# A change to a kernel

A Trainium2 kernel in raw Bass. Each change is traced through the code before it is run; then its result is given, and at the end why.

## The inputs

From the reference program:

~~~python
kernel_name = 'mk_macaron_d1_jaxref_r4_5df440'
~~~

The reference program's inputs, by name, type and shape:

~~~text
L0_attn_x: float32 [1, 4096, 256]
L0_attn_wq: float32 [256, 256]
L0_attn_bq: float32 [256]
L0_attn_wk: float32 [256, 256]
L0_attn_bk: float32 [256]
L0_attn_wv: float32 [256, 256]
L0_attn_bv: float32 [256]
L0_attn_wo: float32 [256, 256]
L0_attn_bo: float32 [256]
L0_ffn_wqkv: float32 [2, 256, 1536]
L0_ffn_q_scale: float32 [2, 64]
L0_ffn_k_scale: float32 [2, 64]
L0_ffn_wo: float32 [2, 512, 256]
L0_ffn_ln_g: float32 [2, 256]
L0_ffn_ln_b: float32 [2, 256]
L0_ffn_w1: float32 [2, 256, 1364]
L0_ffn_b1: float32 [2, 1364]
L0_ffn_w2: float32 [2, 682, 256]
L0_ffn_b2: float32 [2, 256]
~~~

## The kernel

This version passes the check below. Parts that the changes do not touch are left out, as marked.

~~~python
from collections import namedtuple
from contextlib import ExitStack
import numpy as np
import concourse.bass as bass
from concourse import mybir
F32 = mybir.dt.float32
BF16 = mybir.dt.bfloat16
ALU = mybir.AluOpType
ACT = mybir.ActivationFunctionType
AX = mybir.AxisListType
P = 128
D = 256
KC = D // P
S = 4096
NT = S // P
DEPTH = 2
WH = 8
WD = 64
# ... lines 19 to 21 left out
NH = 16
HD = D // NH
GT = 4
NG = NT // GT
GW = GT * P
# ... lines 27 to 30 left out
def tile_at(pair, before, odd, ahead=0):
    p, slot = pair + (odd + ahead) // 2, (odd + ahead) % 2
    return Tile(2 * p + slot, 2 * (p + before) + slot, slot, p + before)
def exists(pair, odd, ahead):
    return not isinstance(pair, int) or 0 <= 2 * pair + odd + ahead < NT
def pass_gate(eng, sem, semaphore, value):
    eng.wait_ge(semaphore, value)
    eng.sem_inc(sem.gates_passed, 1)
# ... lines 39 to 46 left out
def window_attention(nc, m, sem, before):
    with ExitStack() as ctx:
        def sb(name, shape, dt=F32):
            return ctx.enter_context(nc.sbuf_tensor(name + m.tag, shape, dt))
        def ps(name, shape, dt=F32):
            return ctx.enter_context(nc.psum_tensor(name + m.tag, shape, dt))
        X, h = m.X, sb("h", [P, 2, D])
# ... lines 54 to 65 left out
        scores = sb("scores", [P, WH, 2 * P])
        smax = sb("smax", [P, 2, WH])
        nbias = sb("nbias", [P, 2, WH])
        probs = sb("probs", [P, 2, WH, 2 * P])
# ... lines 70 to 83 left out
        def _(sp):
# ... lines 85 to 87 left out
            def load(pair, odd):
                a = tile_at(pair, before, odd)
                if exists(pair, odd, -2):
                    sp.wait_ge(sem.hT_made, a.count - 1)
                    sp.wait_ge(sem.rope_made, a.count - 1)
                nc.sync.dma_start(h[:, a.slot, 0:P], X[:, a.place, 0:P]).then_inc(sem.h_in[a.slot], 16)
                nc.sync.dma_start(h[1:P, a.slot, P:D], X[0:P - 1, a.place, P:D]).then_inc(sem.h_in[a.slot], 16)
                last = m.zeros[0:1, 0:P] if not exists(pair, odd, -1) else X[P - 1:P, a.place - 1, P:D]
# ... lines 96 to 99 left out
            with sp.Fori(1, NT // 2) as pair:
# ... lines 101 to 105 left out
        def _(pe):
            def step(pair, odd):
# ... lines 108 to 110 left out
                if is_cur:
                    pe.wait_ge(sem.qk_rotated, cur.count + 1)
                    for c, slot in ((0, QT), (1, KT)):
                        if is_prv:
                            pe.wait_ge(sem.masked, WH * prv.count + 4 + 2 * c)
                        for j in range(WH // 2):
                            mm = nc.tensor.transpose(ring[:, slot, j * P:(j + 1) * P], qk[:, c, j * P:(j + 1) * P], m.ident[:])
                        mm.then_inc(sem.qkT_made, 1)
                if is_nxt2:
# ... lines 120 to 122 left out
                    elif is_nxt:
                        pe.wait_ge(sem.hT_copied, nxt.count + 1)
                    for c in range(KC):
                        mm = nc.tensor.transpose(ring[:, HT, c * P:(c + 1) * P], h[:, nxt2.slot, c * P:(c + 1) * P], m.ident[:])
                    mm.then_inc(sem.hT_made, 1)
                if is_prv:
                    for n in range(4):
# ... lines 130 to 136 left out
                        for i in range(2):
                            for b in range(2):
                                mm = nc.tensor.transpose(ring[:, PT[n], (2 * i + b) * P:(2 * i + b + 1) * P],
                                                         probs[:, prv.slot, HEAD_ORDER[2 * n + i], b * P:(b + 1) * P], m.ident[:])
                        mm.then_inc(sem.pT_made, 1)
                if is_cur:
# ... lines 143 to 146 left out
                    for half in range(2):
                        if is_prv:
                            pe.wait_ge(sem.pT_copied, 4 * prv.count + 2 * half + 2)
                        for n in range(4):
                            head = 4 * half + n
                            row = WD * (head % 2)
                            mm = nc.tensor.matmul(ring[:, SC[2 * half + n % 2], (n // 2) * 2 * P:(n // 2 + 1) * 2 * P],
# ... lines 154 to 178 left out
                if is_prv:
# ... lines 180 to 182 left out
                    for j in range(INNER // P):
                        mm = nc.tensor.transpose(out_ps[:, j * P:(j + 1) * P], o[:, j * P:(j + 1) * P], m.ident[:])
# ... lines 185 to 199 left out
        def _(act):
            def step(pair, odd):
                cur, nxt, nxt2, prv = (tile_at(pair, before, odd, k) for k in (0, 1, 2, -1))
                is_cur, is_nxt, is_nxt2, is_prv = (exists(pair, odd, k) for k in (0, 1, 2, -1))
                if is_cur:
                    act.wait_ge(sem.qkT_made, 2 * cur.count + 1)
                    nc.scalar.copy(qT[:], ring[:, QT].rearrange("p (j t) -> p j t", t=P)).then_inc(sem.qkT_copied, 1)
                    act.wait_ge(sem.qkT_made, 2 * cur.count + 2)
                    nc.scalar.copy(kT[:, :, cur.slot], ring[:, KT].rearrange("p (j t) -> p j t", t=P)).then_inc(sem.qkT_copied, 1)
                if is_nxt2:
                    act.wait_ge(sem.hT_made, nxt2.count + 1)
                    nc.scalar.copy(hT[:, nxt2.slot], ring[:, HT, 0:D].rearrange("p (c t) -> p c t", t=P)).then_inc(sem.hT_copied, 1)
                if is_prv:
                    for n in range(4):
                        act.wait_ge(sem.pT_made, 4 * prv.count + n + 1)
                        a = HEAD_ORDER[2 * n]
                        nc.scalar.copy(probsT[:, a:a + 3:2], ring[:, PT[n]].rearrange("p (i b t) -> p i b t", i=2, b=2)).then_inc(sem.pT_copied, 1)
                if is_cur:
                    for n, head in enumerate(HEAD_ORDER):
                        if n % 4 == 0:
                            act.wait_ge(sem.nbias_made, 2 * cur.count + n // 4 + 1)
                        nc.scalar.activation(probs[:, cur.slot, head], scores[:, head], ACT.Exp,
# ... lines 222 to 231 left out
        def _(dve):
            def step(pair, odd):
                cur, nxt, nxt2, prv = (tile_at(pair, before, odd, k) for k in (0, 1, 2, -1))
                is_cur, is_nxt, is_nxt2, is_prv = (exists(pair, odd, k) for k in (0, 1, 2, -1))
                if is_cur:
                    mask = m.mask_first if not is_prv else m.masks[:, cur.slot]
                    for n, head in enumerate(HEAD_ORDER):
                        if n % 2 == 0:
                            pass_gate(dve, sem, sem.scores_made, 4 * cur.count + n // 2 + 1)
                        c = n % 2
                        nc.vector.tensor_tensor_reduce(out=scores[:, head], in0=ring[:, SC[n // 2], c * 2 * P:(c + 1) * 2 * P], in1=mask,
                                                       scale=1.0, scalar=-3e38, op0=ALU.add, op1=ALU.max,
# ... lines 244 to 262 left out
                if is_nxt:
# ... lines 264 to 277 left out
                    nc.vector.tensor_reduce(ssq[:, nxt.slot], squares[:].rearrange("p c (h d) -> p (c h) d", d=WD), AX.X, ALU.add).then_inc(sem.ssq_made, 1)
                if is_prv:
                    dve.wait_ge(sem.out_made, prv.count + 1)
                    nc.vector.tensor_tensor(X[:, prv.place], X[:, prv.place], out_ps[:, 0:D], ALU.add).then_inc(sem.x_added, 1)
            stepped(dve, step, -2, NT)
        @block.gpsimd
        def _(pool):
# ... lines 285 to 290 left out
            def step(pair, odd):
# ... lines 292 to 298 left out
                pass_gate(pool, sem, sem.ssq_made, nxt.count + 1)
# ... lines 300 to 304 left out
                nc.gpsimd.tensor_tensor(turned[:, 1], turned[:, 1], crossed[:, 1], ALU.add).then_inc(sem.k_turned, 1)
                nc.gpsimd.tensor_tensor(qk[:, 0], turned[:, 0], crossed[:, 0], ALU.add)
# ... lines 307 to 313 left out
def mlp(nc, m, sem, before):
    widths = [min(P, HID - c * P) for c in range(NC)]
    with ExitStack() as ctx:
        def sb(name, shape, dt=F32):
            return ctx.enter_context(nc.sbuf_tensor(name + m.tag, shape, dt))
        def ps(name, shape, dt=F32):
            return ctx.enter_context(nc.psum_tensor(name + m.tag, shape, dt))
        X, h = m.X, sb("mh", [P, GT, D])
# ... lines 322 to 326 left out
        hT = sb("mhT", [P, KC, GW])
        gate = sb("gate", [P, 2, GW])
        u = sb("u", [P, NC, GW])
        xb = sb("xb", [P, GT, D])
        turn_ps = ps("turn_ps", [P, 2, 4, P])
        ag_ps = ps("ag_ps", [P, 2, 2, GW])
        y_ps = ps("y_ps", [P, 2, 512])
        block = ctx.enter_context(nc.Block())
        def groups(eng, body):
            with eng.Fori(0, NG - 1) as g:
                body(g, before + g, True)
            body(NG - 1, before + NG - 1, False)
        @block.sync
        def _(sp):
            def load(g, count, first):
                if not first:
                    sp.wait_ge(sem.ln_applied, GT * count)
                nc.sync.dma_start(h[:, :, 0:P], X[:, bass.ds(g * GT, GT), 0:P]).then_inc(sem.mh_in, 16)
                nc.sync.dma_start(h[1:P, :, P:D], X[0:P - 1, bass.ds(g * GT, GT), P:D]).then_inc(sem.mh_in, 16)
                before_group = m.zeros[0:1, 0:P] if first else X[P - 1:P, g * GT - 1, P:D]
                nc.sync.dma_start(h[0:1, 0, P:D], before_group).then_inc(sem.mh_in, 16)
                nc.sync.dma_start(h[0:1, 1:GT, P:D], X[P - 1:P, bass.ds(g * GT, GT - 1), P:D]).then_inc(sem.mh_in, 16)
            load(0, before, True)
            with sp.Fori(1, NG) as g:
                load(g, before + g, False)
        @block.tensor
        def _(pe):
            def turn(count):
                for t in range(GT):
# ... lines 356 to 358 left out
                    for c in range(KC):
                        mm = nc.tensor.transpose(turn_ps[:, t % 2, c], hn[:, t, c * P:(c + 1) * P], m.ident[:])
# ... lines 361 to 363 left out
            def body(g, count, more):
                pe.wait_ge(sem.mhT_copied, GT * count + GT)
                for c, w in enumerate(widths):
                    if c >= 2:
                        pe.wait_ge(sem.u_made, NC * count + c - 1)
                    for half in range(2):
                        for k in range(KC):
                            mm = nc.tensor.matmul(ag_ps[0:w, c % 2, half], m.w1[:, k, half * HID + c * P:half * HID + c * P + w],
                                                  hT[:, k], start=(k == 0), stop=(k == KC - 1))
                    mm.then_inc(sem.ag_made, 1)
                if more:
# ... lines 375 to 386 left out
        def _(act):
            act.wait_ge(sem.w_mlp_in, m.w_mlp_count(before))
            def body(g, count, more):
# ... lines 390 to 396 left out
        def _(dve):
            def layernorm(count):
# ... lines 399 to 401 left out
                for t in range(GT):
                    pass_gate(dve, sem, sem.stats_made, GT * count + t + 1)
# ... lines 404 to 407 left out
            def hidden(c, w, count):
                dve.wait_ge(sem.gelu_made, NC * count + c + 1)
                nc.vector.scalar_tensor_tensor(out=u[0:w, c], in0=ag_ps[0:w, c % 2, 0], scalar=m.b1[0:w, 0, c:c + 1],
                                               in1=gate[0:w, c % 2], op0=ALU.add, op1=ALU.mult).then_inc(sem.u_made, 1)
            def copy_turned(t, count):
                dve.wait_ge(sem.mhT_made, GT * count + t + 1)
                for k in range(KC):
                    mm = nc.vector.tensor_scalar(hT[:, k, t * P:(t + 1) * P], turn_ps[:, t % 2, k],
                                                 m.ln[:, 0, k:k + 1], m.ln[:, 1, k:k + 1], ALU.mult, ALU.add)
                mm.then_inc(sem.mhT_copied, 1)
            dve.wait_ge(sem.w_mlp_in, m.w_mlp_count(before))
            layernorm(before)
            for t in range(GT):
                copy_turned(t, before)
            def body(g, count, more):
                for c, w in enumerate(widths):
                    if c == 2 and more:
                        layernorm(count + 1)
                    if c == 0 and not isinstance(count, int) or c == 0 and count > before:
                        dve.wait_ge(sem.y_made, GT * count)
                    hidden(c, w, count)
                if more:
                    for t in range(GT):
                        copy_turned(t, count + 1)
                for t in range(GT):
# ... lines 433 to 435 left out
                    nc.vector.tensor_tensor(X[:, g * GT + t], xb[:, t], y_ps[:, t % 2, 0:D], ALU.add).then_inc(sem.mx_added, 1)
            groups(dve, body)
        @block.gpsimd
        def _(pool):
            def rstds(count):
                pass_gate(pool, sem, sem.mv_made, GT * count + GT)
                nc.gpsimd.tensor_scalar(shifted_var[:], mv[:, :, 1], EPS, None, ALU.add).then_inc(sem.eps_added, 1)
# ... lines 443 to 446 left out
            def body(g, count, more):
                if not isinstance(count, int) or count > before:
                    pool.wait_ge(sem.mx_added, GT * count)
                nc.gpsimd.tensor_tensor(xb[:], X[:, bass.ds(g * GT, GT)], m.b2[:].unsqueeze(1).broadcast_to([P, GT, D]), ALU.add).then_inc(sem.xb_made, 1)
                if more:
# ... lines 452 to 455 left out
def rejoin(nc, m, sem, base, scale, store, normalise):
    X = m.X
    with ExitStack() as ctx:
        def sb(name, shape, dt=F32):
            return ctx.enter_context(nc.sbuf_tensor(name + m.tag, shape, dt))
# ... lines 461 to 469 left out
        def chunk(dram, q):
            return dram.rearrange("(t p) d -> p t d", p=P)[:, q * CT:(q + 1) * CT]
        block = ctx.enter_context(nc.Block())
        @block.sync
        def _(sp):
            for q in range(NQ if base is not None else 0):
                if scale is None:
                    nc.sync.dma_start(X[:, q * CT:(q + 1) * CT], chunk(base, q)).then_inc(base_in[q], 16)
                    continue
                if q >= 2:
                    sp.wait_ge(joined, q - 1)
                nc.sync.dma_start(part[:, q % 2], chunk(base, q)).then_inc(base_in[q], 16)
        @block.scalar
        def _(act):
            if store is not None:
                for q in range(NQ):
                    act.wait_ge(joined, q + 1)
                    nc.scalar.dma_start(chunk(store, q), X[:, q * CT:(q + 1) * CT]).then_inc(stored[q], 16)
# ... lines 488 to 490 left out
        def _(dve):
            if scale is not None:
                for q in range(NQ):
                    dve.wait_ge(base_in[q], 16)
                    x = X[:, q * CT:(q + 1) * CT].rearrange("p t d -> p (t d)")
                    nc.vector.scalar_tensor_tensor(out=x, in0=x, scalar=scale, in1=part[:, q % 2].rearrange("p t d -> p (t d)"),
                                                   op0=ALU.mult, op1=ALU.add).then_inc(joined, 1)
            if normalise:
                for q in range(NQ):
                    if scale is None and base is not None:
                        dve.wait_ge(base_in[q], 16)
                    elif scale is not None:
# ... lines 503 to 505 left out
                    for t in range(CT):
                        nc.vector.bn_stats(stats[:, t], X[:, q * CT + t]).then_inc(stats_made, 1)
# ... lines 508 to 511 left out
                    for t in range(CT):
                        nc.vector.tensor_scalar(X[:, q * CT + t], X[:, q * CT + t], mv[:, t, 0:1], rstd[:, t:t + 1],
                                                ALU.subtract, ALU.mult)
        @block.gpsimd
        def _(pool):
            if normalise:
                for q in range(NQ):
                    pool.wait_ge(mv_made, CT * (q + 1))
                    nc.gpsimd.tensor_scalar(shifted_var[:], mv[:, :, 1], EPS, None, ALU.add).then_inc(eps_added, 1)
                    pool.wait_ge(eps_added, q + 1)
                    nc.gpsimd.tensor_tensor(rstd[:], shifted_var[:], m.minus_half[:, 0:CT], ALU.pow).then_inc(rstd_made, 1)
def project_heads(nc, m, sem):
    X = m.X
    with ExitStack() as ctx:
        def sb(name, shape, dt=F32):
            return ctx.enter_context(nc.sbuf_tensor(name, shape, dt))
        def ps(name, shape, dt=F32):
            return ctx.enter_context(nc.psum_tensor(name, shape, dt))
        names = """c_w_in c_xT_made c_xT_copied qk_summed v_summed v_biased qk_biased turned_made crossed_made rot_made high_made
            rest_made mid_made parts_made partsT_made partsT_copied""".split()
# ... lines 532 to 538 left out
        tab = sb("c_tab", [P, 2, 2, 2, HD])
# ... lines 540 to 553 left out
        def _(sp):
            nc.sync.dma_start(w[:], m.cwqkv_dram).then_inc(w_in, 16)
            nc.sync.dma_start(bias[:], m.cbias_dram.partition_broadcast(P)).then_inc(w_in, 16)
            def load(pair, odd):
                a = tile_at(pair, 0, odd)
                if exists(pair, odd, -2):
                    sp.wait_ge(xT_made, a.count - 1)
                    sp.wait_ge(crossed_made, a.count - 1)
                    sp.wait_ge(turned_made, a.count - 1)
                nc.sync.dma_start(x[:, a.slot], X[:, a.place]).then_inc(tile_in[a.slot], 16)
                nc.sync.dma_start(tab[:, a.slot], m.crope_dram[a.place]).then_inc(tile_in[a.slot], 16)
            def store(pair, odd):
                a = tile_at(pair, 0, odd)
                sp.wait_ge(partsT_copied, 2 * a.count + 2)
# ... lines 568 to 571 left out
            with sp.Fori(2, NT // 2) as pair:
# ... lines 573 to 577 left out
            for slot in range(2):
                sp.wait_ge(parts_out[slot], 16 * (NT // 2))
        @block.tensor
        def _(pe):
            def step(pair, odd):
                if exists(pair, odd, 1):
# ... lines 584 to 587 left out
                    for c in range(KC):
                        mm = nc.tensor.transpose(xT_ps[:, c * P:(c + 1) * P], x[:, a.slot, c * P:(c + 1) * P], m.ident[:])
# ... lines 590 to 604 left out
                if exists(pair, odd, -2):
                    a = tile_at(pair, 0, odd, -2)
                    pe.wait_ge(parts_made, a.count + 1)
                    for qk in range(2):
                        if exists(pair, odd, -3):
                            pe.wait_ge(partsT_copied, 2 * a.count)
                        for n in range(6):
                            mm = nc.tensor.transpose(partsT_ps[:, qk, n], parts[:, a.slot, qk, n // 2, (n % 2) * P:(n % 2 + 1) * P], m.identb[:])
# ... lines 613 to 615 left out
        def _(act):
            def step(pair, odd):
                if exists(pair, odd, 1):
                    a = tile_at(pair, 0, odd, 1)
                    act.wait_ge(xT_made, a.count + 1)
                    nc.scalar.copy(xT[:, a.slot], xT_ps[:, 0:D].rearrange("p (c t) -> p c t", t=P)).then_inc(xT_copied, 1)
                if exists(pair, odd, -1):
                    a = tile_at(pair, 0, odd, -1)
                    act.wait_ge(rot_made, a.count + 1)
                    if exists(pair, odd, -3):
                        act.wait_ge(partsT_made, 2 * a.count - 2)
                    nc.scalar.copy(parts[:, a.slot, :, 0], rot[:, a.slot]).then_inc(high_made, 1)
                    act.wait_ge(rest_made, a.count + 1)
                    nc.scalar.copy(parts[:, a.slot, :, 1], rest[:, a.slot]).then_inc(mid_made, 1)
                if exists(pair, odd, -2):
                    a = tile_at(pair, 0, odd, -2)
                    if exists(pair, odd, -4):
                        act.wait_ge(parts_out[a.slot], 16 * a.turn)
                    for qk in range(2):
                        act.wait_ge(partsT_made, 2 * a.count + 1 + qk)
                        nc.scalar.copy(partsT[:, a.slot, 6 * qk:6 * qk + 6], partsT_ps[:, qk, 0:6]).then_inc(partsT_copied, 1)
            stepped(act, step, -1, NT + 1)
        @block.vector
        def _(dve):
            dve.wait_ge(w_in, 32)
            def step(pair, odd):
                if exists(pair, odd, 0):
                    a = tile_at(pair, 0, odd)
                    dve.wait_ge(qk_summed, a.count + 1)
                    if exists(pair, odd, -2):
                        dve.wait_ge(crossed_made, a.count - 1)
                    nc.vector.tensor_tensor(qkb[:, a.slot].rearrange("p c n -> p (c n)"), qk_ps[:], bias[:, 0:2 * D], ALU.add).then_inc(qk_biased, 1)
                    pass_gate(dve, sem, v_summed, a.count + 1)
                    nc.vector.tensor_tensor(m.V[:, a.place, :, 0:HD], v_ps[:, 0:D].rearrange("p (h d) -> p h d", d=HD),
                                            bias[:, 2 * D:3 * D].rearrange("p (h d) -> p h d", d=HD), ALU.add).then_inc(v_biased, 1)
                    if exists(pair, odd, -2):
                        dve.wait_ge(rot_made, a.count - 1)
                    dve.wait_ge(tile_in[a.slot], 32 * a.turn + 32)
                    dve.wait_ge(qk_biased, a.count + 1)
                    nc.vector.tensor_tensor(turned[:, a.slot].rearrange("p c (h d) -> p c h d", d=HD),
                                            qkb[:, a.slot].rearrange("p c (h d) -> p c h d", d=HD),
                                            tab[:, a.slot, :, 0].unsqueeze(2).broadcast_to([P, 2, NH, HD]), ALU.mult).then_inc(turned_made, 1)
                if exists(pair, odd, -1):
                    a = tile_at(pair, 0, odd, -1)
                    dve.wait_ge(high_made, a.count + 1)
                    nc.vector.tensor_tensor(rest[:, a.slot], rot[:, a.slot], parts[:, a.slot, :, 0], ALU.subtract).then_inc(rest_made, 1)
                    dve.wait_ge(mid_made, a.count + 1)
                    nc.vector.tensor_tensor(parts[:, a.slot, :, 2], rest[:, a.slot], parts[:, a.slot, :, 1], ALU.subtract).then_inc(parts_made, 1)
            stepped(dve, step, -1, NT + 1)
        @block.gpsimd
        def _(pool):
            nc.gpsimd.memset(m.V[:, :, :, HD:HD + 1], 1.0)
            def step(pair, odd):
                if not exists(pair, odd, 0):
                    return
                a = tile_at(pair, 0, odd)
                pool.wait_ge(tile_in[a.slot], 32 * a.turn + 32)
                pool.wait_ge(qk_biased, a.count + 1)
                if exists(pair, odd, -2):
                    pool.wait_ge(rot_made, a.count - 1)
                pairs = lambda t: t.rearrange("p c (n two) -> p c n two", two=2)
                for c in range(2):
                    for e in range(2):
                        mm = nc.gpsimd.tensor_tensor(
                            crossed[:, a.slot, c].rearrange("p (h n two) -> p h n two", two=2, h=NH)[:, :, :, e],
                            qkb[:, a.slot, c].rearrange("p (h n two) -> p h n two", two=2, h=NH)[:, :, :, 1 - e],
                            tab[:, a.slot, c, 1].rearrange("p (n two) -> p n two", two=2)[:, :, e].unsqueeze(1).broadcast_to([P, NH, HD // 2]), ALU.mult)
                mm.then_inc(crossed_made, 1)
                pool.wait_ge(crossed_made, a.count + 1)
                pool.wait_ge(turned_made, a.count + 1)
                if exists(pair, odd, -2):
                    pool.wait_ge(parts_made, a.count - 1)
                nc.gpsimd.tensor_tensor(rot[:, a.slot], turned[:, a.slot], crossed[:, a.slot], ALU.add).then_inc(rot_made, 1)
            stepped(pool, step, -1, NT + 1)
Q_PARTS = [0, 0, 0, 1, 1, 2]
K_PARTS = [0, 1, 2, 0, 1, 0]
# ... lines 692 to 719 stand in the diff
        max_parts = sb("d_max_parts", [P, 3, NT], BF16)
        maxT = sb("d_maxT", [3 * NT, P], BF16)
        st = ps("d_st", [P, 2, 2, GW])
        s_ps = ps("d_s", [P, 2, GW])
        o_ps = ps("d_o", [P, 2, 512])
        block = ctx.enter_context(nc.Block())
        def heads(eng, body):
            with eng.Fori(0, NH // 2 - 1) as pair:
                for b in range(2):
                    body(2 * pair + b, b, True)
            body(NH - 2, 0, True)
            body(NH - 1, 1, False)
        @block.sync
        def _(sp):
            def load(h, b):
                for n, part in enumerate(Q_PARTS):
                    nc.sync.dma_start(q[n * HD:(n + 1) * HD, b], m.parts_dram[part, bass.ds(h * HD, HD)]).then_inc(stack_in[b], 16)
                for n, part in enumerate(K_PARTS):
                    nc.sync.dma_start(k[n * HD:(n + 1) * HD, b], m.parts_dram[3 + part, bass.ds(h * HD, HD)]).then_inc(stack_in[b], 16)
            def max_rows(h, b):
                sp.wait_ge(maxT_copied, h + 1)
                nc.sync.dma_start(m.max_dram.rearrange("a (t c) -> (a t) c", c=P), maxT[:]).then_inc(max_row_in, 16)
                sp.wait_ge(max_row_in, 16 * h + 16)
                nc.sync.dma_start(q[SROWS:MROWS, b], m.max_dram).then_inc(max_in, 16)
            load(0, 0)
            load(1, 1)
            max_rows(0, 0)
            def body(h, b, more):
# ... lines 748 to 779 stand in the diff
                if n == 0:
                    pe.wait_ge(max_in, 16 * h + 16)
                pe.wait_ge(exp_made, FREE_ST + len(PAIRS) * h + n - 1)
                for j in range(2):
                    diagonal = j0 >= GT * g
                    mm = nc.tensor.matmul(st[:, n % 2, j, col:GW], k[0:MROWS, b, (j0 + j) * P:(j0 + j + 1) * P],
                                          q[0:MROWS, b, g * GW + col:(g + 1) * GW], start=True, stop=not diagonal)
                    if diagonal:
# ... lines 788 to 842 stand in the diff
                dve.wait_ge(max_made, 4 * h + 2)
                nc.vector.tensor_tensor(max_rest[:], neg_max[:], max_parts[:, 0], ALU.subtract).then_inc(max_made, 1)
                dve.wait_ge(max_made, 4 * h + 3)
# ... lines 846 to 891 stand in the diff
    with ExitStack() as ctx:
        def sb(name, shape, dt=F32):
            return ctx.enter_context(nc.sbuf_tensor(name, shape, dt))
        def ps(name, shape, dt=F32):
            return ctx.enter_context(nc.psum_tensor(name, shape, dt))
        names = "e_w_in recip_made o_made oT_made oT_copied y_made base_made joined".split()
        w_in, recip_made, o_made, oT_made, oT_copied, y_made, base_made, joined = (ctx.enter_context(nc.semaphore("e_" + n)) for n in names)
        mid_in, late_out = ([ctx.enter_context(nc.semaphore(f"e_{n}{i}")) for i in range(2)] for n in ("mid_in", "late_out"))
        w = sb("e_w", [P, KC, D])
        bias = sb("e_bias", [P, D])
        recip = sb("e_recip", [P, 2, NH])
        o = sb("e_o", [P, 2, D])
        oT = sb("e_oT", [P, 2, KC, P])
        mid = sb("e_mid", [P, 2, D])
        base = sb("e_base", [P, 2, D])
        late = sb("e_late", [P, 2, D])
        oT_ps = ps("e_oT_ps", [P, 2, 512])
        y_ps = ps("e_y_ps", [P, 2, 512])
        block = ctx.enter_context(nc.Block())
        @block.sync
        def _(sp):
            nc.sync.dma_start(w[:], m.cwo_dram).then_inc(w_in, 16)
            nc.sync.dma_start(bias[:], m.cbo_dram.partition_broadcast(P)).then_inc(w_in, 16)
            def load(pair, odd):
                a = tile_at(pair, 0, odd)
                if exists(pair, odd, -2):
                    sp.wait_ge(base_made, a.count - 1)
                nc.sync.dma_start(mid[:, a.slot], m.mid_dram[bass.ts(a.place, P)]).then_inc(mid_in[a.slot], 16)
            for s in range(2):
                load(s // 2, s % 2)
            with sp.Fori(1, NT // 2) as pair:
                for odd in range(2):
                    load(pair, odd)
        @block.tensor
        def _(pe):
            def step(pair, odd):
                if exists(pair, odd, 0):
                    a = tile_at(pair, 0, odd)
                    pe.wait_ge(o_made, a.count + 1)
                    if exists(pair, odd, -2):
                        pe.wait_ge(oT_copied, a.count - 1)
                    for c in range(KC):
                        mm = nc.tensor.transpose(oT_ps[:, a.slot, c * P:(c + 1) * P], o[:, a.slot, c * P:(c + 1) * P], m.ident[:])
                    mm.then_inc(oT_made, 1)
                if exists(pair, odd, -1):
                    a = tile_at(pair, 0, odd, -1)
                    pe.wait_ge(oT_copied, a.count + 1)
                    if exists(pair, odd, -3):
                        pe.wait_ge(joined, a.count - 1)
                    else:
                        pe.wait_ge(w_in, 32)
                    for c in range(KC):
                        mm = nc.tensor.matmul(y_ps[:, a.slot, 0:D], oT[:, a.slot, c], w[:, c], start=(c == 0), stop=(c == KC - 1))
                    mm.then_inc(y_made, 1)
            stepped(pe, step, 0, NT)
        @block.scalar
        def _(act):
            def step(pair, odd):
                if exists(pair, odd, 0):
                    a = tile_at(pair, 0, odd)
                    act.wait_ge(oT_made, a.count + 1)
                    if exists(pair, odd, -2):
                        act.wait_ge(y_made, a.count - 1)
                    nc.scalar.copy(oT[:, a.slot], oT_ps[:, a.slot, 0:D].rearrange("p (c t) -> p c t", t=P)).then_inc(oT_copied, 1)
                if exists(pair, odd, -1):
                    a = tile_at(pair, 0, odd, -1)
                    act.wait_ge(joined, a.count + 1)
                    nc.scalar.dma_start(m.late_dram[bass.ts(a.place, P)], late[:, a.slot]).then_inc(late_out[a.slot], 16)
            stepped(act, step, 0, NT)
            for slot in range(2):
                act.wait_ge(late_out[slot], 16 * (NT // 2))
        @block.vector
        def _(dve):
            def step(pair, odd):
                if exists(pair, odd, 0):
                    a = tile_at(pair, 0, odd)
                    nc.vector.reciprocal(recip[:, a.slot], m.O[:, a.place, :, HD]).then_inc(recip_made, 1)
                    pass_gate(dve, sem, recip_made, a.count + 1)
                    if exists(pair, odd, -2):
                        pass_gate(dve, sem, oT_made, a.count - 1)
                    nc.vector.tensor_tensor(o[:, a.slot].rearrange("p (h d) -> p h d", d=HD), m.O[:, a.place, :, 0:HD],
                                            recip[:, a.slot].unsqueeze(2).broadcast_to([P, NH, HD]), ALU.mult).then_inc(o_made, 1)
                if exists(pair, odd, -1):
# ... lines 975 to 979 left out
                    nc.vector.tensor_tensor(late[:, a.slot], base[:, a.slot], y_ps[:, a.slot, 0:D], ALU.add).then_inc(joined, 1)
                    pass_gate(dve, sem, joined, a.count + 1)
                    nc.vector.tensor_copy(X[:, a.place], late[:, a.slot])
            stepped(dve, step, 0, NT)
        @block.gpsimd
        def _(pool):
            pool.wait_ge(w_in, 32)
            def step(pair, odd):
                if exists(pair, odd, 0):
# ... lines 989 to 992 left out
                    nc.gpsimd.tensor_tensor(base[:, a.slot], mid[:, a.slot], bias[:], ALU.add).then_inc(base_made, 1)
            stepped(pool, step, 0, NT)
ATTENTION_SEMS = """h_in:2 rope_in:2 w_attn_in rope_made hT_made hT_copied qkT_made qkT_copied pT_made pT_copied
    scores_made masked nbias_made probs_made rsum_made o_summed o_made oT_made oT_copied out_made x_added
    qk_made v_made v_copied squared qk_read ssq_made ssq_kept rnorm_made k_turned qk_rotated window_cleared""".split()
MLP_SEMS = """mh_in w_mlp_in stats_made mv_made eps_added rstd_made ln_applied mhT_made mhT_copied ag_made gelu_made
    u_made y_made xb_made mx_added""".split()
# ... lines 1000 to 1008 left out
def window_tables():
    half = np.arange(0, WD, 2, dtype=np.float32)
    inv = (np.float32(1.0) / np.float32(10000.0) ** (half / np.float32(WD))).astype(np.float32)
    t = np.arange(S, dtype=np.float32)
    freqs = t[:, None] * inv[None, :]
    base = (half + np.float32(0.4 * WD)) / np.float32(1.4 * WD)
# ... lines 1015 to 1022 left out
def build(nc, a, out, stage=99):
    with ExitStack() as ctx:
        m, made = Memory(), {}
        def sb(name, shape, dt=F32):
            return ctx.enter_context(nc.sbuf_tensor(name, shape, dt))
        for name in ATTENTION_SEMS + MLP_SEMS + ["consts_in", "gates_passed"]:
            name, _, n = name.partition(":")
            each = [ctx.enter_context(nc.semaphore(name + (str(i) if n else ""))) for i in range(int(n or 1))]
            made[name] = each if n else each[0]
        sem = namedtuple("Semaphores", made)(**made)
        m.X = sb("X", [P, NT, D])
        m.ident = sb("ident", [P, P])
        m.identb = sb("identb", [P, P], BF16)
# ... lines 1036 to 1069 left out
        m.half = lambda h, b: (h - b) // 2
        m.w_mlp_count = lambda before: before * (16 * 6 // NG) + 96
        m.w_attn_count = lambda before: before * (48 // (NT // 2)) + 48
        with nc.Block() as block:
            @block.sync
            def _(sp):
                nc.sync.dma_start(m.ident[:], a["ident"]).then_inc(sem.consts_in, 16)
                nc.sync.dma_start(m.masks[:], a["masks"]).then_inc(sem.consts_in, 16)
                nc.sync.dma_start(m.identb[:], a["identb"]).then_inc(sem.consts_in, 16)
                nc.sync.dma_start(m.cmask[:], a["cmask"]).then_inc(sem.consts_in, 16)
                sp.wait_ge(sem.consts_in, 64)
            @block.gpsimd
            def _(pool):
                nc.gpsimd.memset(m.zeros[:], 0.0)
                nc.gpsimd.memset(m.minus_half[:], -0.5)
        def stack(call):
            with nc.Fori(0, DEPTH) as layer:
# ... lines 1087 to 1089 left out
                mlp(nc, m, sem, (call * DEPTH + layer) * NG)
# ... lines 1091 to 1095 left out
        with nc.sbuf_tensor("V", [P, NT, NH, HD + 1], F32) as m.V:
            project_heads(nc, m, sem)
            with nc.sbuf_tensor("O", [P, NT, NH, HD + 1], F32) as m.O:
# ... lines 1099 to 1105 left out
def causal_tables():
    dim = np.arange(HD // 2, dtype=np.float32)
    div = np.exp((np.float32(2.0) * dim / np.float32(HD) * np.float32(np.log(10000.0))).astype(np.float32)).astype(np.float32)
    theta = (np.arange(S, dtype=np.float32)[:, None] / div[None, :]).astype(np.float32).astype(np.float64)
    cos = np.repeat(np.cos(theta), 2, -1)
    sin = np.stack([-np.sin(theta), np.sin(theta)], -1).reshape(S, HD)
    both = np.stack([cos, sin], 1)
    tables = np.stack([both * HD ** -0.5, both], 1)
    return np.ascontiguousarray(tables.reshape(NT, P, 2, 2, HD).astype(np.float32))
# ... lines 1115 to 1118 left out
def arrays(i):
# ... lines 1120 to 1126 left out
    return {
# ... lines 1128 to 1132 left out
        "crope": causal_tables(), "cmask": causal_masks(), "identb": np.eye(P, dtype=mybir.dt.np(BF16)),
        "rope": window_tables(), "masks": window_masks(), "ident": np.eye(P, dtype=np.float32),
    }
def kernel(**inputs):
# ... lines 1137 to 1139 left out
    laid_out = arrays({name: np.asarray(v) for name, v in inputs.items()})
    tensors = {name: nc.dram_tensor(f"in_{name}_dram", v.shape, mybir.dt.from_np(v.dtype), kind="ExternalInput").ap()
               for name, v in laid_out.items()}
    out = nc.dram_tensor("out_dram", [S, D], F32, kind="ExternalOutput").ap()
    build(nc, tensors, out)
    result = run_bass_kernel_spmd(nc, [{f"in_{name}_dram": v for name, v in laid_out.items()}], core_ids=[0])
    return result.results[0]["out_dram"].reshape(1, S, D)
~~~

## The check

Each version is built for the chip and then run in the instruction-level simulator with its race detector on. The run must end, and the outputs must be finite and agree with the reference within bounds. A version can fail by a data race, a semaphore race, a deadlock, NaN or inf, wrong values, a read of memory that it has not written, or a refusal by the build. The simulator fills memory that was never written with NaN and refuses most reads of bytes that still belong to an earlier tile.

## Change 1, to the kernel above

~~~diff
--- before.py
+++ after.py
@@ -692,28 +692,45 @@
 SROWS = len(Q_PARTS) * HD
 MROWS = SROWS + 3
 PAIRS = [(g, j) for g in range(NG) for j in range(0, GT * (g + 1), 2)]
+NQUAD = len(PAIRS) // 2
+GROUP_END = {(g + 1) * (g + 2) // 2 - 1: g for g in range(NG)}
 CHUNKS = [(t, c) for t in range(NT) for c in range(t // GT + 1)]
-LEAD, TRAIL = 5, 5
-FILL = [[] for _ in PAIRS]
-for _i in range(len(CHUNKS)):
-    FILL[LEAD + _i * (len(PAIRS) - LEAD - TRAIL) // len(CHUNKS)].append(_i)
-TURN = len(PAIRS) - 3
+LEAD, TRAIL = 3, 7
+def quad_items():
+    items = [[] for _ in range(NQUAD)]
+    for i in range(len(CHUNKS)):
+        items[LEAD + i * (NQUAD - LEAD - TRAIL) // len(CHUNKS)].append(("chunk", i))
+    items[NQUAD - TRAIL + 1].append(("maxima", 0))
+    for quad, g in GROUP_END.items():
+        if g < NG - 1:
+            items[quad + 1].append(("sums", g))
+    return items
+ITEMS = quad_items()
+FIRST_ITEMS = [("chunk", i) for i in range(len(CHUNKS))] + [("maxima", 0)]
+HEAD_ITEMS = [item for quad in ITEMS for item in quad] + [("sums", NG - 1)]
+LAST_ITEMS = [item for item in HEAD_ITEMS if item[0] == "sums"]
 FREE_ST, FREE_PROBS, FREE_O = 2, 4, 2
-S_ITEMS = len(CHUNKS) + 1
+def item_count(h, item, more):
+    if isinstance(h, int) and h < 0:
+        return FIRST_ITEMS.index(item)
+    return len(FIRST_ITEMS) + len(HEAD_ITEMS) * h + (HEAD_ITEMS if more else LAST_ITEMS).index(item)
+def item_slot(h, b, item, more):
+    return item_count(h if isinstance(h, int) and h < 0 else b, item, more) % 2
 def causal_attention(nc, m, sem):
     with ExitStack() as ctx:
         def sb(name, shape, dt=F32):
             return ctx.enter_context(nc.sbuf_tensor(name, shape, dt))
         def ps(name, shape, dt=F32):
             return ctx.enter_context(nc.psum_tensor(name, shape, dt))
-        names = "s_made s_read st_made exp_made pv_done o_read v_in max_made split_made maxT_copied max_in max_row_in rows_set".split()
-        (s_made, s_read, st_made, exp_made, pv_done, o_read, v_in, max_made, split_made, maxT_copied, max_in, max_row_in,
+        names = "s_made s_read st_made exp_made pv_done o_read v_cleared v_in max_made split_made maxT_copied max_in max_row_in rows_set".split()
+        (s_made, s_read, st_made, exp_made, pv_done, o_read, v_cleared, v_in, max_made, split_made, maxT_copied, max_in, max_row_in,
          rows_set) = (ctx.enter_context(nc.semaphore("d_" + n)) for n in names)
         stack_in = [ctx.enter_context(nc.semaphore(f"d_stack_in{i}")) for i in range(2)]
         q = sb("d_q", [P, 2, S], BF16)
         k = sb("d_k", [P, 2, S], BF16)
         probs = sb("d_probs", [P, 4, 2, GW])
-        vh = sb("d_v", [P, 2, NT, HD + 1])
+        vh = sb("d_v", [P, 2, NT, 32])
+        sums = sb("d_sums", [P, 2, GW])
         chunk_max = sb("d_chunk_max", [P, NT, NG])
         neg_max = sb("d_neg_max", [P, NT])
         max_rest = sb("d_max_rest", [P, NT])
@@ -748,32 +765,38 @@
                 if more:
                     max_rows(h + 1, 1 - b)
                 if more and not (isinstance(h, int) and h + 2 >= NH):
-                    sp.wait_ge(pv_done, FREE_PROBS + len(PAIRS) * (h + 1))
+                    sp.wait_ge(exp_made, FREE_ST + len(PAIRS) * (h + 1))
                     load(h + 2, b)
             heads(sp, body)
         @block.tensor
         def _(pe):
-            def chunk(h, b, i):
+            def chunk(h, b, i, slot):
                 t, c = CHUNKS[i]
                 w = min(GW, (t + 1) * P - c * GW)
-                n = S_ITEMS * b + i
-                slot = n % 2
                 if i == 0:
-                    pe.wait_ge(stack_in[b], 192 * (h // 2 if isinstance(h, int) else m.half(h, b)) + 192)
-                if not (isinstance(h, int) and h == 0 and i < 2):
-                    pe.wait_ge(s_read, S_ITEMS * h + i - 1)
+                    pe.wait_ge(stack_in[b], 192 * ((h - b) // 2) + 192)
                 last = c == t // GT
                 mm = nc.tensor.matmul(s_ps[:, slot, 0:w], q[0:SROWS, b, t * P:(t + 1) * P], k[0:SROWS, b, c * GW:c * GW + w],
                                       start=True, stop=not last)
                 if last:
                     mm = nc.tensor.matmul(s_ps[:, slot, w - P:w], m.identb[:], m.cmask[:, 2], start=False, stop=True)
                 mm.then_inc(s_made, 1)
-            def turn_maxima(h, b):
-                slot = (S_ITEMS * b + len(CHUNKS)) % 2
-                pe.wait_ge(s_read, S_ITEMS * h + len(CHUNKS) - 1)
-                pe.wait_ge(split_made, h + 1)
-                nc.tensor.transpose(s_ps[0:3 * NT, slot, 0:P // 2].bitcast(BF16), max_parts[:].rearrange("p a t -> p (a t)"),
-                                    m.identb[:]).then_inc(s_made, 1)
+            def item(h, b, which, more):
+                n, slot = item_count(h, which, more), item_slot(h, b, which, more)
+                if not (isinstance(n, int) and n < 2):
+                    pe.wait_ge(s_read, n - 1)
+                kind, i = which
+                if kind == "chunk":
+                    chunk(h + 1, 1 - b, i, slot)
+                elif kind == "maxima":
+                    pe.wait_ge(split_made, h + 2)
+                    nc.tensor.transpose(s_ps[0:3 * NT, slot, 0:P // 2].bitcast(BF16), max_parts[:].rearrange("p a t -> p (a t)"),
+                                        m.identb[:]).then_inc(s_made, 1)
+                else:
+                    pe.wait_ge(o_read, FREE_O + NG * h + i + 1)
+                    for t in range(GT):
+                        mm = nc.tensor.transpose(s_ps[:, slot, t * P:(t + 1) * P], sums[:, i % 2, t * P:(t + 1) * P], m.ident[:])
+                    mm.then_inc(s_made, 1)
             def scores(h, b, n):
                 g, j0 = PAIRS[n]
                 col = P * max(0, j0 - GT * g)
@@ -788,55 +811,64 @@
                         mm = nc.tensor.matmul(st[:, n % 2, j, col:col + P * (j + 1)], m.identb[:],
                                               m.cmask[:, 1 - j:2].rearrange("p a i -> p (a i)"), start=False, stop=True)
                 mm.then_inc(st_made, 1)
-            def sum_values(h, b, n):
-                g, j0 = PAIRS[n]
-                pe.wait_ge(exp_made, FREE_ST + len(PAIRS) * h + n + 1)
-                if n == 0:
+            def sum_values(h, b, quad):
+                g, j0 = PAIRS[2 * quad]
+                pe.wait_ge(exp_made, FREE_ST + len(PAIRS) * h + 2 * quad + 2)
+                if quad == 0:
                     pe.wait_ge(v_in, h + 1)
                 if j0 == 0:
                     pe.wait_ge(o_read, FREE_O + NG * h + g - 1)
-                for j in range(j0, j0 + 2):
-                    for t in range(max(j, GT * g), GT * (g + 1)):
-                        i = t % GT
-                        mm = nc.tensor.matmul(o_ps[:, g % 2, i * (HD + 1):(i + 1) * (HD + 1)], probs[:, n % 4, j - j0, i * P:(i + 1) * P],
-                                              vh[:, b, j], start=(j == 0 and i == 0), stop=(j == t), skip_group_check=True)
-                mm.then_inc(pv_done, 1)
+                for c in range(4):
+                    col = P * c if j0 == GT * g else 0
+                    mm = nc.tensor.matmul(o_ps[32 * c:32 * c + 32, g % 2, col:GW], vh[:, b, j0 + c],
+                                          probs[:, (2 * quad + c // 2) % 4, c % 2, col:GW],
+                                          start=(j0 == 0), stop=(j0 == GT * g), skip_group_check=True)
+                mm.then_inc(pv_done, 2)
             pe.sem_inc(pv_done, FREE_PROBS)
             pe.wait_ge(rows_set, 2)
-            for i in range(len(CHUNKS)):
-                chunk(0, 0, i)
-            turn_maxima(0, 0)
+            for which in FIRST_ITEMS:
+                item(-1, 1, which, True)
+            for n in range(2):
+                scores(0, 0, n)
             def body(h, b, more):
-                scores(h, b, 0)
-                for n in range(len(PAIRS)):
-                    if n + 1 < len(PAIRS):
-                        scores(h, b, n + 1)
-                    if more:
-                        for i in FILL[n]:
-                            chunk(h + 1, 1 - b, i)
-                        if n == TURN:
-                            turn_maxima(h + 1, 1 - b)
-                    sum_values(h, b, n)
+                for quad in range(NQUAD):
+                    items = [i for i in ITEMS[quad] if more or i[0] == "sums"]
+                    third = -(-len(items) // 3)
+                    for which in items[:third]:
+                        item(h, b, which, more)
+                    for j in range(2):
+                        if quad + 1 < NQUAD:
+                            scores(h, b, 2 * quad + 2 + j)
+                        elif more:
+                            scores(h + 1, 1 - b, j)
+                        for which in items[third * (j + 1):third * (j + 2)]:
+                            item(h, b, which, more)
+                    sum_values(h, b, quad)
+                item(h, b, ("sums", NG - 1), more)
             heads(pe, body)
         @block.scalar
         def _(act):
             act.sem_inc(exp_made, FREE_ST)
+            act.sem_inc(o_read, FREE_O)
+            def copy_sums(h, g):
+                quad = (g + 1) * (g + 2) // 2 - 1
+                act.wait_ge(pv_done, FREE_PROBS + len(PAIRS) * h + 2 * quad + 2)
+                nc.scalar.copy(sums[:, g % 2], o_ps[:, g % 2]).then_inc(o_read, 1)
             def body(h, b, more):
                 for n, (g, j0) in enumerate(PAIRS):
                     col = P * max(0, j0 - GT * g)
                     act.wait_ge(st_made, len(PAIRS) * h + n + 1)
                     act.wait_ge(pv_done, FREE_PROBS + len(PAIRS) * h + n - 3)
                     nc.scalar.activation(probs[:, n % 4, :, col:GW], st[:, n % 2, :, col:GW], ACT.Exp).then_inc(exp_made, 1)
+                    if n > 2 and n % 2 == 0 and n // 2 - 2 in GROUP_END:
+                        copy_sums(h, GROUP_END[n // 2 - 2])
+                for quad in (NQUAD - 2, NQUAD - 1):
+                    if quad in GROUP_END:
+                        copy_sums(h, GROUP_END[quad])
             heads(act, body)
         @block.vector
         def _(dve):
-            def chunk_maxima(h, b, i):
-                t, c = CHUNKS[i]
-                w = min(GW, (t + 1) * P - c * GW)
-                dve.wait_ge(s_made, S_ITEMS * h + i + 1)
-                nc.vector.tensor_reduce(chunk_max[:, t, c:c + 1], s_ps[:, (S_ITEMS * b + i) % 2, 0:w], AX.X, ALU.max).then_inc(s_read, 1)
             def split_maxima(h):
-                dve.wait_ge(s_read, S_ITEMS * h + len(CHUNKS))
                 nc.vector.tensor_reduce(neg_max[:], chunk_max[:], AX.X, ALU.max, negate=True).then_inc(max_made, 1)
                 dve.wait_ge(max_made, 4 * h + 1)
                 nc.vector.tensor_copy(max_parts[:, 0], neg_max[:]).then_inc(max_made, 1)
@@ -846,46 +878,47 @@
                 nc.vector.tensor_copy(max_parts[:, 1], max_rest[:]).then_inc(max_made, 1)
                 dve.wait_ge(max_made, 4 * h + 4)
                 nc.vector.tensor_tensor(max_parts[:, 2], max_rest[:], max_parts[:, 1], ALU.subtract).then_inc(split_made, 1)
-            def copy_turned(h, b):
-                dve.wait_ge(s_made, S_ITEMS * h + S_ITEMS)
-                slot = (S_ITEMS * b + len(CHUNKS)) % 2
-                if not (isinstance(h, int) and h == 0):
-                    dve.wait_ge(max_row_in, 16 * h)
-                nc.vector.tensor_copy(maxT[:], s_ps[0:3 * NT, slot, 0:P // 2].bitcast(BF16)).then_inc(s_read, 1)
-                dve.wait_ge(s_read, S_ITEMS * h + S_ITEMS)
-                dve.sem_inc(maxT_copied, 1)
-            def read_sums(h, g):
-                pass_gate(dve, sem, pv_done, FREE_PROBS + len(PAIRS) * h + PAIRS.index((g, GT * (g + 1) - 2)) + 1)
-                nc.vector.tensor_copy(m.O[:, GT * g:GT * (g + 1), h], o_ps[:, g % 2, 0:GT * (HD + 1)].rearrange("p (t d) -> p t d", t=GT)).then_inc(o_read, 1)
-            dve.sem_inc(o_read, FREE_O)
+            def item(h, b, which, more):
+                n, slot = item_count(h, which, more), item_slot(h, b, which, more)
+                kind, i = which
+                if kind == "chunk":
+                    t, c = CHUNKS[i]
+                    w = min(GW, (t + 1) * P - c * GW)
+                    dve.wait_ge(s_made, n + 1)
+                    nc.vector.tensor_reduce(chunk_max[:, t, c:c + 1], s_ps[:, slot, 0:w], AX.X, ALU.max).then_inc(s_read, 1)
+                    if i == len(CHUNKS) - 1:
+                        dve.wait_ge(s_read, n + 1)
+                        split_maxima(h + 1)
+                elif kind == "maxima":
+                    dve.wait_ge(s_made, n + 1)
+                    if not (isinstance(h, int) and h < 0):
+                        dve.wait_ge(max_row_in, 16 * (h + 1))
+                    nc.vector.tensor_copy(maxT[:], s_ps[0:3 * NT, slot, 0:P // 2].bitcast(BF16)).then_inc(s_read, 1)
+                    dve.wait_ge(s_read, n + 1)
+                    dve.sem_inc(maxT_copied, 1)
+                else:
+                    pass_gate(dve, sem, s_made, n + 1)
+                    nc.vector.tensor_reduce(m.O[:, GT * i:GT * (i + 1), h],
+                                            s_ps[:, slot].rearrange("p (t c d) -> p t d c", t=GT, c=4)[:, :, 0:HD + 1],
+                                            AX.X, ALU.add).then_inc(s_read, 1)
             nc.vector.memset(k[SROWS:MROWS], 1.0).then_inc(rows_set, 1)
             nc.vector.memset(chunk_max[:], -3e38).then_inc(rows_set, 1)
             dve.wait_ge(rows_set, 2)
-            for i in range(len(CHUNKS)):
-                chunk_maxima(0, 0, i)
-            split_maxima(0)
-            copy_turned(0, 0)
+            for which in FIRST_ITEMS:
+                item(-1, 1, which, True)
             def body(h, b, more):
-                for n in range(len(PAIRS)):
-                    if more:
-                        for i in FILL[n]:
-                            chunk_maxima(h + 1, 1 - b, i)
-                        if FILL[n] and FILL[n][-1] == len(CHUNKS) - 1:
-                            split_maxima(h + 1)
-                        if n == TURN:
-                            copy_turned(h + 1, 1 - b)
-                    g, j0 = PAIRS[n - 1]
-                    if n and j0 == GT * (g + 1) - 2:
-                        read_sums(h, g)
-                read_sums(h, NG - 1)
+                for which in HEAD_ITEMS if more else LAST_ITEMS:
+                    item(h, b, which, more)
             heads(dve, body)
         @block.gpsimd
         def _(pool):
-            nc.gpsimd.tensor_copy(vh[:, 0], m.V[:, :, 0]).then_inc(v_in, 1)
+            nc.gpsimd.memset(vh[:], 0.0).then_inc(v_cleared, 1)
+            pool.wait_ge(v_cleared, 1)
+            nc.gpsimd.tensor_copy(vh[:, 0, :, 0:HD + 1], m.V[:, :, 0]).then_inc(v_in, 1)
             def body(h, b, more):
                 if more:
                     pass_gate(pool, sem, pv_done, FREE_PROBS + len(PAIRS) * h)
-                    nc.gpsimd.tensor_copy(vh[:, 1 - b], m.V[:, :, h + 1]).then_inc(v_in, 1)
+                    nc.gpsimd.tensor_copy(vh[:, 1 - b, :, 0:HD + 1], m.V[:, :, h + 1]).then_inc(v_in, 1)
             heads(pool, body)
 def project_out(nc, m, sem):
     X = m.X
~~~

### Trace

1. The hunks, in order.
 - Schedule tables: `LEAD, TRAIL = 3, 7`, `quad_items`, `ITEMS`, `FIRST_ITEMS`, `HEAD_ITEMS`, `LAST_ITEMS`, `item_count`, `item_slot`. `FILL`, `TURN`, `S_ITEMS` go away.
 - Memory: `vh` grows from `HD + 1` to 32 columns; new `sums` [P, 2, 512] F32; new semaphore `v_cleared`.
 - SP: reload of `q`/`k` now waits on `exp_made` instead of `pv_done`.
 - PE: one `item` stream through two `s_ps` slots (chunk, maxima, sums); `sum_values` per quad, with `vh` stationary and outputs at partitions 32c of `o_ps`; `pv_done` rises by 2.
 - ACT: `copy_sums` moves `o_ps` to `sums` and raises `o_read`.
 - DVE: `item` reads `s_ps`; the sums case reduces over c into `m.O`.
 - Pool: clears `vh`, then copies `V` into 17 columns.

2. Tables with numbers. NG = 8 and GT = 4, so `PAIRS` holds 2·36 = 72 entries and NQUAD = 36. `GROUP_END` is {0:0, 2:1, 5:2, 9:3, 14:4, 20:5, 27:6, 35:7}. `CHUNKS` holds 4·36 = 144. Chunk i goes to quad 3 + i·26//144, from 3 up to 28. Maxima sits in quad 30. Sums sit in quads 1, 3, 6, 10, 15, 21, 28. Hence `FIRST_ITEMS` = 145, `HEAD_ITEMS` = 144 + 1 + 7 + 1 = 153, `LAST_ITEMS` = 8. Quads 0 and 2 hold nothing, and quad 1 holds exactly `[("sums", 0)]`.

3. Do PE and DVE agree on item numbers and slots? `item_count` is 145 + 153h + index; 153 is odd and h has the parity of b, so `item_slot` computed from b matches. Thirds with `-(-len(items) // 3)` keep list order, and DVE walks the same order. The wait `pe.wait_ge(s_read, n - 1)` frees slot n % 2 after item n − 2 was read. For h = 15 the tail of eight sums follows 145 + 153·15. Numbering is consistent.

4. Is the `q`/`k` reload early? `exp_made` ≥ 2 + 72(h+1) means every exp of head h is done, hence every `st` matmul that reads `q[b]`, `k[b]`. The chunk matmuls for head h ran still earlier in PE's stream. Dropping `pv_done` is harmless, since `sum_values` reads neither buffer.

5. Now PE's first trips. Before `body`: the 145 first items, then `scores(0, 0, 0)` and `scores(0, 0, 1)`, so `st_made` reaches 2. Quad 0: no items, third = 0; `scores` 2 and 3, each waiting on `exp_made` ≥ 2 + n − 1 (3 and 4), which ACT meets with exps 0 and 1; `st_made` reaches 4. Then `sum_values(0, 0, 0)` waits on `exp_made` ≥ 4, which is met, and on `v_in` ≥ 1. It raises `pv_done` from 4 to 6.

6. Quad 1: `items` = [("sums", 0)], so third = −(−1 // 3) = 1 and `items[:1]` runs before either `scores` call of this quad. The sums branch executes `pe.wait_ge(o_read, FREE_O + NG * h + i + 1)`, that is 2 + 0 + 0 + 1 = 3. Who brings `o_read` to 3?

7. ACT starts with `act.sem_inc(o_read, FREE_O)`, giving 2. The only other increment is in `copy_sums`. For g = 0 it is reached under `if n > 2 and n % 2 == 0 and n // 2 - 2 in GROUP_END`. n = 2 is excluded; n = 4 gives 4 // 2 − 2 = 0, which is in the table. The call stands after the activation of n = 4 in the loop body, and that activation is preceded by `act.wait_ge(st_made, len(PAIRS) * h + n + 1)`, a wait for 5.

8. `st_made` = 5 needs `scores(0, 0, 4)`. In PE's stream that is `scores(h, b, 2 * quad + 2 + j)` with quad = 1, j = 0, issued after the sums item of step 6. PE therefore waits for `o_read` 3, ACT waits for `st_made` 5, and each increment lies behind the other's wait. `DVE` raises neither semaphore now: its former `dve.sem_inc(o_read, FREE_O)` and `read_sums` were removed.

9. Could reordering release it? The page on TensorE in the Trainium skill lets only weight loads be pulled ahead of running matmuls, while matmuls stay in program order; the explicit semaphore wait also stands ahead of the later scores. ACT is strict FIFO by the same page. No other engine supplies either count, so the cycle does not depend on timing.

10. Do other quads repeat this? Quad 3 has about six chunks plus sums 1, so third = 3 and the sums item falls in the last slice, after `scores` 8 and 9; ACT copies after n = 8, so it is satisfied. On the last head (`more` False) each filtered list is a lone sums item, and the same cycle would return.

11. A second suspicion: are all bytes that `copy_sums` reads written? For g = 0, `j0 == GT * g` is true while `start` is also true, so quadrant c is written only from column 128c. Columns below that in quadrants 1 to 3 have no write in this group, and no printed memset covers `o_ps`. The PSUM page says `first_mm` clears bits and not data. So copying the whole `o_ps[:, 0]` would pick up unwritten or stale bytes for head 0. For g ≥ 1 the j0 = 0 quad writes all 512 columns. This is a real fault, but the copy lies behind the activation of n = 4, which never starts.

12. Remaining places. `vh` is zeroed, `v_cleared` is waited for, then `V` is copied in, so columns 17 to 31 are zero. PSUM is 4 + 2 + 2 = 8 banks as before. The outputs start at partitions 0, 32, 64, 96, legal column tile positions by the TensorE page. SBUF grows by 3840 + 4096 bytes per partition; the total cannot be formed.

13. Weighing: the unwritten columns of step 11 would matter only after the copy, whereas the cycle of steps 6 to 8 is met first, at head 0, quad 1, on every schedule. The forecast is that the run never ends: PE and ACT block on each other.

Verdict before the run: it deadlocks (chance of passing: 2 in 100).

### Result

The version deadlocked.

~~~text
DeadlockException: Deadlock detected!
simulate(): machine quiescent with 13 timeline(s) still parked — deadlock:
  Core 0: PE waits for ACT, ACT waits for PE.
  The program has branches, so an instruction said to be still to come may never run.
  Core 0: PE is stuck at I-4161 (Matmult, kernel.py:798): d_o_read (Sem202) is 2 and must be >= 3. ACT I-8060 (TensorCopy, kernel.py:856) would add 1, but comes 3 instructions after I-8055, where ACT is stuck; 31 more instructions would add to it.
  Core 0: ACT is stuck at I-8055 (EventSemaphore, just before kernel.py:862): d_st_made (Sem199) is 4 and must be >= 5. PE I-4134 (Matmult, kernel.py:808) adds 1 on each pass of its loop, and PE is stuck in that loop at I-4161; 285 more instructions would add to it.
  Core 0: PL is stuck at I-11351 (EventSemaphore, just before kernel.py:921): d_pv_done (Sem201) is 6 and must be >= 76. PE I-4152 (Matmult, kernel.py:823) adds 2 on each pass of its loop, and PE is stuck in that loop at I-4161; 143 more instructions would add to it.
  Core 0: DVE is stuck at I-9577 (EventSemaphore, just before kernel.py:901): d_s_made (Sem197) is 145 and mus
~~~

## Trying a fix

Steps 6 to 8: PE at I-4161 has `d_o_read` 2 of 3, ACT at I-8055 has `d_st_made` 4 of 5; the DVE line is cut. `items[quad + 1]` set it off; sums must follow `copy_sums`'s gating scores on every head. Step 11's unwritten columns need zeros.

~~~diff
--- before.py
+++ after.py
@@ -704,5 +704,5 @@
     for quad, g in GROUP_END.items():
         if g < NG - 1:
-            items[quad + 1].append(("sums", g))
+            items[quad + 2].append(("sums", g))
     return items
 ITEMS = quad_items()
@@ -824,4 +824,7 @@
                                           probs[:, (2 * quad + c // 2) % 4, c % 2, col:GW],
                                           start=(j0 == 0), stop=(j0 == GT * g), skip_group_check=True)
+                    for t in range(c if g == 0 else 0):
+                        mm = nc.tensor.matmul(o_ps[32 * c:32 * c + 32, g % 2, t * P:(t + 1) * P], m.ident[0:96, 96:P],
+                                              m.ident[0:96, :], start=False, stop=True, skip_group_check=True)
                 mm.then_inc(pv_done, 2)
             pe.sem_inc(pv_done, FREE_PROBS)
~~~

Sums for a group ending at quad q now follow scores 2q+4, which its copy needs. The last such item sits in quad 29, before maxima; the 153 items keep their parity. Group 0's missing columns receive products with an all-zero block of `m.ident`, after `start=True` cleared their bits. The risks are a refusal of the 96-row, 32-column matmul or another fault hidden until now; both look smaller than the two faults closed. Chance of passing: 84 in 100.

The patched version passed the check.

The run confirms that the two edits together end the deadlock and give values within bounds; the patched version was not run on a chip. The delayed sums cure the cycle. The zero products cure step 11's unwritten columns, but no run tested that hunk alone. Given up are one quad of earliness for seven sums items and six extra matmuls a head. By the code, keeping `quad + 1` and issuing sums items behind the first `scores` call would also break the cycle; that was not run.

## Why change 1 failed

The rule for the cycle is in the code: a consumer on PE may wait for ACT's copy only behind the scores that this copy's activation needs. Before the change PE waited on `o_read` only for the group two back, and DVE copied `o_ps` behind its wait for `pv_done` and the items ahead of it in its stream, all of which PE issued before it waited for that copy. For the second fault the PSUM page gives the rule: a first matmul clears bits over the bank and quadrants, not data. The old layout wrote every column that `read_sums` read.

On a chip (not run) the same semaphores would hang, since by the TensorE page matmuls keep program order and ScalarE is strict FIFO.

The trace in hindsight. The forecast was right, and steps 6 to 8 decided it. Recounted: 72 pairs, 36 quads, 153 head items, 3840 and 4096 bytes. Step 11's second fault, unwritten columns of `o_ps` for g = 0, was not reached in the failing run; the patched version writes them, so no run shows what the check would have said of it. Step 12 left the SBUF total open; the program was built and simulated, which settles it.

To carry over. When one engine waits for another's work, look at every wait ahead of that work in the other engine's stream, and check that none needs an increment that the first engine issues only after its own wait. Where a schedule table places the waiting item, check each placement: here a list with one item runs it before both `scores` calls, which happens in quad 1 of every head and in each quad with a sums item on the last head.
